# A change to a kernel

A Trainium2 kernel in Tile. Each change is traced through the code before it is run; then its result is given, and at the end why.

## The inputs

From the reference program:

~~~python
kernel_name = 'mk_decoder_postln_d1_seqx_r4_1c490b'
~~~

The reference program's inputs, by name, type and shape:

~~~text
x: float32 [16, 256, 512]
fside_S2_0: float32 [256]
ctx_2048: float32 [16, 256, 512]
L0_attn_w_norm: float32 [512]
L0_attn_W_in: float32 [2576, 512]
L0_attn_w_conv: float32 [1024, 1, 4]
L0_attn_dt_bias: float32 [16]
L0_attn_A_log: float32 [16]
L0_attn_W_h2i: float32 [1024, 16]
L0_attn_W_out: float32 [512, 1024]
L0_xattn_k: float32 [32, 512]
L0_ffn_W: float32 [512, 512]
L0_ffn_b: float32 [512]
L0_ffn_lora_A: float32 [8, 16, 512]
L0_ffn_lora_B: float32 [8, 512, 16]
L0_ffn_gate_w: float32 [8, 512]
L0_ffn_gate_b: float32 [8]
~~~

## The kernel

This version passes the check below. Parts that the changes do not touch are left out, as marked.

~~~python
from contextlib import ExitStack
import concourse.bass as bass
import concourse.tile as tile
from concourse import mybir
from concourse.masks import make_identity
from concourse._compat import with_exitstack
F32 = mybir.dt.float32
AF = mybir.ActivationFunctionType
ALU = mybir.AluOpType
AX = mybir.AxisListType
PSUM = bass.MemoryType.PSUM
P = 128
B, S, D = 16, 256, 512
KD = D // P
NTOK = B * S
DI = 1024
NI = DI // P
H1, NST = 16, 16
HT = H1 * NST // P
HH = P // NST
RMS_EPS = 1.1920929e-07
LN_EPS = 1e-05
GT = 512
TT = GT // P
GB = GT // S
NH = 8
HX = S // NH
NL = D // P
NE, R = 8, 16
ER = NE * R
def layer_norm_stats(nc, pool, nhalf, src, tag):
    st = pool.tile([P, 6], F32, tag=f"st_{tag}", name=f"st_{tag}")
    nc.vector.bn_stats(st, src)
    mv = pool.tile([P, 2], F32, tag=f"mv_{tag}", name=f"mv_{tag}")
    nc.vector.bn_aggr(mv, st)
    ve = pool.tile([P, 1], F32, tag=f"ve_{tag}", name=f"ve_{tag}")
    nc.vector.tensor_scalar_add(ve, mv[:, 1:2], LN_EPS)
    rs = pool.tile([P, 1], F32, tag=f"rs_{tag}", name=f"rs_{tag}")
    nc.gpsimd.tensor_tensor(rs, ve, nhalf[:, 0:1], ALU.pow)
    return mv, rs
# ... lines 41 to 65 left out
):
    nc = tc.nc
    const = ctx.enter_context(tc.tile_pool(name="const", bufs=1))
    ident = const.tile([P, P], F32, name="ident")
    make_identity(nc, ident)
    nhalf = const.tile([P, TT], F32, name="nhalf")
    nc.gpsimd.memset(nhalf, -0.5)
    ctx.enter_context(tc.manual_schedule())
    dram = ctx.enter_context(tc.tile_pool(name="dram", bufs=1, space=bass.MemoryType.DRAM))
    SH = S // P
    first = [dram.tile([B, P, D], F32, name=f"first{i}") for i in range(SH)]
    wp = ctx.enter_context(tc.tile_pool(name="w", bufs=1))
    big = ctx.enter_context(tc.tile_pool(name="big", bufs=2))
    q2 = ctx.enter_context(tc.tile_pool(name="q2", bufs=2))
    q3 = ctx.enter_context(tc.tile_pool(name="q3", bufs=3))
    ps_t = ctx.enter_context(tc.tile_pool(name="ps_t", bufs=2, space=PSUM))
    ps_s = ctx.enter_context(tc.tile_pool(name="ps_s", bufs=2, space=PSUM))
    def load_T(h):
        T = q2.tile([P, D], F32, tag="T", name="T")
        nc.sync.dma_start(T, toep[h])
        return T
    def load_c(h):
        cT = q3.tile([P, NL, P], F32, tag="cT", name="cT")
        nc.sync.dma_start(cT, ctxT[h].rearrange("(c p) t -> p c t", p=P))
        return cT
    def load_v(h):
        vn = q3.tile([P, D], F32, tag="vn", name="vn", bufs=1)
        sh, hs = divmod(h, P // NH)
        nc.sync.dma_start(vn, first[sh][:, hs * NH : (hs + 1) * NH, :])
        return vn
    def turned_v(vn):
        tr = ps_t.tile([P, NL, P], F32, tag="tr", name="tr")
        for lc in range(NL):
            nc.tensor.transpose(tr[:, lc, :], vn[:, lc * P : (lc + 1) * P], ident)
        vT = q2.tile([P, NL, P], F32, tag="vT", name="vT")
        nc.scalar.copy(vT, tr)
        return vT
    def new_kv():
        return big.tile([P, NL, B, NH, NH], F32, tag="big", name="kv")
    def products(vT, cT, kv, mb):
        nc.vector.tensor_tensor(
            kv[:, mb],
            vT[:, mb].rearrange("p (b i) -> p b i", i=NH).unsqueeze(2)
            .to_broadcast([P, B, NH, NH]),
            cT[:, mb].rearrange("p (b j) -> p b j", j=NH).unsqueeze(3)
            .to_broadcast([P, B, NH, NH]),
            ALU.mult,
        )
    with ExitStack() as s1:
        w1 = s1.enter_context(tc.tile_pool(name="w1", bufs=1))
        xp = s1.enter_context(tc.tile_pool(name="x1", bufs=2 * TT))
        p1 = s1.enter_context(tc.tile_pool(name="p1", bufs=1))
        p2 = s1.enter_context(tc.tile_pool(name="p2", bufs=2))
        gp = s1.enter_context(tc.tile_pool(name="gp", bufs=NI))
        ps_mm = s1.enter_context(tc.tile_pool(name="ps_mm", bufs=4, space=PSUM))
        xg = x.rearrange("b (c p) d -> (b c) p d", p=P)
        xTg = xT.rearrange("(k p) n -> p k n", p=P)
        NG = NTOK // GT
        def load_x(g):
            xs = []
            for t in range(TT):
                xt = xp.tile([P, D], F32, tag="xt", name="xt")
                nc.sync.dma_start(xt, xg[g * TT + t])
                xs.append(xt)
            return xs
        xnT = p1.tile([P, KD, GT], F32, name="xnT")
# ... lines 132 to 137 left out
        XT = p1.tile([P, 4, 2, S], F32, name="XT")
        for i in range(4):
            Xs[f"T{i + 1}"] = XT[:, i]
        def load_xT(g, queue):
            queue.dma_start(xnT, xTg[:, :, g * GT : (g + 1) * GT])
        A11, A12, A22, S3, S1, S2, S4 = range(7)
        def token_sums(eng):
            eng.tensor_tensor(Xs["T1"], Xs["12"], Xs["11"], ALU.subtract)
            eng.tensor_tensor(Xs["T2"], Xs["22"], Xs["T1"], ALU.subtract)
            eng.tensor_tensor(Xs["T3"], Xs["22"], Xs["12"], ALU.subtract)
            eng.tensor_tensor(Xs["T4"], Xs["21"], Xs["T2"], ALU.subtract)
        def weight_sums(eng, w, p):
            eng.tensor_tensor(w[:, p, S1], w[:, p, S3], w[:, p, A22], ALU.add)
            eng.tensor_tensor(w[:, p, S2], w[:, p, S1], w[:, p, A11], ALU.subtract)
            eng.tensor_tensor(w[:, p, S3], w[:, p, A11], w[:, p, S3], ALU.subtract)
            eng.tensor_tensor(w[:, p, S4], w[:, p, A12], w[:, p, S2], ALU.subtract)
        xs_next = load_x(0)
        wn = wp.tile([P, KD], F32, name="wn")
        nc.scalar.dma_start(wn, w_norm.rearrange("(k p) -> p k", p=P))
        load_xT(0, nc.scalar)
        w_xi = big.tile([P, NI // 2, 7, 2, P], F32, tag="big", name="w_xi")
        for p in range(NI // 2):
            nc.sync.dma_start(w_xi[:, p, 0:4], Wxi[:, p])
        wc = w1.tile([P, NI, 4], F32, name="wc")
        nc.scalar.dma_start(wc, w_conv.rearrange("(c p) o k -> p c (o k)", p=P))
        w_dt = w1.tile([P, KD, 2 * H1], F32, name="w_dt")
        nc.scalar.dma_start(w_dt, WdtT.rearrange("(k p) t -> p k t", p=P))
        dtb = w1.tile([P, H1], F32, name="dtb")
        nc.sync.dma_start(dtb, dt_bias.partition_broadcast(P))
        expA = w1.tile([P, H1], F32, name="expA")
        nc.sync.dma_start(expA, A_log.partition_broadcast(P))
        w_z = big.tile([P, NI // 2, 7, 2, P], F32, tag="big", name="w_z")
        for p in range(NI // 2):
            nc.sync.dma_start(w_z[:, p, 0:4], Wz[:, p])
        w_bc = w1.tile([P, 2, 7, 2, P], F32, name="w_bc")
        nc.sync.dma_start(w_bc[:, :, 0:4], Wbc)
        w_h = w1.tile([P, 2, P], F32, name="w_h")
# ... lines 175 to 180 left out
        w_o = w1.tile([P, NI, D], F32, name="w_o")
        nc.sync.dma_start(w_o, WoutT.rearrange("(c p) d -> p c d", p=P))
        xis = [p1.tile([P, GB, S + 3], F32, name=f"xi{i}") for i in range(4)]
        for t in xis:
            nc.gpsimd.memset(t[:, :, 0:3], 0.0)
        mean = w1.tile([P, 2, NST], F32, name="mean")
# ... lines 187 to 189 left out
        sel = w1.tile([P, HT, 4, 2 * H1], F32, name="sel")
        nc.gpsimd.memset(sel, 0.0)
        def bank():
            return ps_mm.tile([P, 512], F32, tag="mm", name="mm")
        def product(ps, w, p, a, b, start=False, stop=False, upon=False):
            for kc in range(2):
                nc.tensor.matmul(
                    ps,
                    w[:, p, a, kc, :],
                    Xs[b][:, kc, :],
                    start=start and kc == 0,
                    stop=stop and kc == 1,
                    skip_group_check=upon,
                )
        def first_products(w, p, third):
            al, be = [
                ps_s.tile([P, 512], F32, tag="s", name="s") if third else bank() for _ in range(2)
            ]
            product(al[:, 0:S], w, p, A11, "11", start=True)
            product(al[:, S:], w, p, S2, "T2", stop=True)
            product(be[:, 0:S], w, p, S1, "T1", start=True)
            product(be[:, S:], w, p, S3, "T3", stop=True)
            return al, be
        def first_sums(al, be, to):
            u = p2.tile([P, S], F32, tag="u", name="u", bufs=3)
            nc.scalar.copy(u, al[:, 0:S])
            nc.vector.tensor_tensor(u, u, al[:, S:], ALU.add)
            nc.vector.tensor_tensor(to[3], u, be[:, S:], ALU.add)
            nc.vector.tensor_tensor(to[3], to[3], be[:, 0:S], ALU.add)
            return u
        def last_products(al, be, w, p):
            product(al[:, 0:S], w, p, A12, "21", upon=True)
            product(be[:, 0:S], w, p, S4, "22", upon=True)
            product(be[:, S:], w, p, A22, "T4", upon=True)
        def last_sums(al, be, u, to, func):
            nc.scalar.activation(to[0], al[:, 0:S], func)
            nc.vector.tensor_tensor(to[1], u, be[:, 0:S], ALU.add)
            nc.vector.tensor_tensor(to[2], u, be[:, S:], ALU.add)
        def rms(xs):
            ss = p2.tile([P, TT], F32, tag="ss", name="ss")
            for t in range(TT):
                sq = p2.tile([P, D], F32, tag="acc", name="sq", bufs=6)
                nc.scalar.activation(sq, xs[t], AF.Square, accum_out=ss[:, t : t + 1])
            ms = p2.tile([P, TT], F32, tag="ms", name="ms")
            nc.vector.tensor_scalar(ms, ss, 1.0 / D, RMS_EPS, ALU.mult, ALU.add)
            rstd = p2.tile([P, TT], F32, tag="rstd", name="rstd")
            nc.gpsimd.tensor_tensor(rstd, ms, nhalf, ALU.pow)
            return rstd
        def along_tokens(rstd):
            ps = ps_t.tile([P, GT], F32, tag="tr", name="rt")
            for t in range(TT):
                nc.tensor.matmul(
                    ps[:, t * P : (t + 1) * P],
                    rstd[:, t : t + 1].to_broadcast([P, P]),
                    ident,
                    start=True,
                    stop=True,
                )
            return ps
        def normed(rt):
            for kc in range(KD):
                nc.vector.scalar_tensor_tensor(
                    xnT[:, kc, :], xnT[:, kc, :], wn[:, kc : kc + 1], rt, ALU.mult, ALU.mult
                )
        bcs = [P, TT, H1]
        def dt_heads():
            d32 = ps_t.tile([P, P], F32, tag="tr", name="d32")
            for kc in range(KD):
                for q in range(TT):
                    nc.tensor.matmul(
                        d32[32 * q : 32 * (q + 1), :],
                        w_dt[:, kc, :],
                        xnT[:, kc, q * P : (q + 1) * P],
                        start=(kc == 0),
                        stop=(kc == KD - 1),
                    )
            dsb = p1.tile([P, P], F32, tag="dsb", name="dsb")
            nc.scalar.copy(dsb, d32)
            return dsb
        def widened(src, ht):
            wide = p2.tile([P, TT, HH, NST], F32, tag="wide", name="wide")
            nc.gpsimd.tensor_copy(
                wide,
                src[:, :, ht * HH : (ht + 1) * HH]
                .unsqueeze(3)
                .to_broadcast([P, TT, HH, NST]),
            )
            return wide
        def small(name):
            return p1.tile(bcs, F32, tag=name, name=name)
        def decays(dsb):
            dtok = ps_t.tile([P, TT, 2 * H1], F32, tag="tr", name="dtok")
            nc.tensor.transpose(dtok.rearrange("p t h -> p (t h)"), dsb, ident)
            dt, ab, e = small("dt"), small("ab"), small("e")
            nc.vector.tensor_tensor(
                dt, dtok[:, :, 0:H1], dtb.unsqueeze(1).to_broadcast(bcs), ALU.add
            )
            nc.vector.tensor_scalar(ab, dt, -1.0, None, ALU.mult)
            nc.vector.tensor_tensor(ab, ab, dt, ALU.max)
            nc.scalar.activation(e, ab, AF.Exp, scale=-1.0)
            yield
            u1, lg = small("u1"), small("lg")
            nc.vector.tensor_scalar_add(u1, e, 1.0)
            nc.scalar.activation(lg, u1, AF.Ln)
            yield
            same = small("same")
            nc.vector.tensor_scalar(same, u1, 1.0, None, ALU.is_equal)
            nc.vector.tensor_tensor(lg, lg, same, ALU.add)
            nc.vector.tensor_scalar_add(u1, u1, -1.0)
            nc.vector.tensor_tensor(u1, u1, same, ALU.add)
            nc.vector.reciprocal(u1, u1)
            nc.vector.tensor_tensor(lg, lg, u1, ALU.mult)
            nc.vector.tensor_tensor(lg, lg, e, ALU.mult)
            nc.vector.tensor_scalar(dt, dt, 0.0, None, ALU.max)
            nc.vector.tensor_tensor(dt, dt, lg, ALU.add)
            dA = small("dA")
            nc.vector.tensor_tensor(dA, dt, expA.unsqueeze(1).to_broadcast(bcs), ALU.mult)
            nc.scalar.activation(dA, dA, AF.Exp, scale=-1.0)
            dts[:] = [dt, dA]
            wides[:] = [widened(dt, 0), widened(dA, 0)]
            yield
        dts, wides = [], []
        def spread(wide):
            ps = ps_t.tile([P, GT], F32, tag="tr", name="bc")
            for t in range(TT):
                nc.tensor.transpose(
                    ps[:, t * P : (t + 1) * P],
                    wide[:, t].rearrange("p h n -> p (h n)"),
                    ident,
                )
            return ps
# ... lines 321 to 338 left out
        heads = {}
        for g in range(NG):
# ... lines 341 to 344 left out
            else:
                Ts, cTs = [load_T(0), load_T(1)], [load_c(0), load_c(1)]
            accs, zs, silus = [], [], []
            def places(kind, p):
                if kind == "x":
                    two = [t[:, :, 3:] for t in (xis[2 * p % 4], xis[2 * p % 4 + 1])]
                    return [t[:, b, :] for t in two for b in range(GB)]
                if kind == "z":
                    two = [gp.tile([P, GT], F32, tag="zs", name="zs") for _ in range(2)]
                    zs.extend(two)
                else:
                    two = [p2.tile([P, GT], F32, tag=kind, name=kind) for _ in range(2)]
                    (Bs if kind == "b" else Cs).extend(two)
                return [t[:, b * S : (b + 1) * S] for t in two for b in range(GB)]
            Bs, Cs = [], []
            def mixed(c):
                xi = xis[c % 4]
                acc = p2.tile([P, GB, S], F32, tag="acc", name="acc", bufs=6)
                nc.vector.tensor_scalar(acc, xi[:, :, 3:], wc[:, c, 3:4], None, ALU.mult)
                for k in range(2, -1, -1):
                    nc.vector.scalar_tensor_tensor(
                        acc, xi[:, :, k : k + S], wc[:, c, k : k + 1], acc, ALU.mult, ALU.add
                    )
                accs.append(acc)
                silus.append(acc)
            def head_means(ht):
                xm = ps_t.tile([P, GT], F32, tag="tr", name="xm")
# ... lines 372 to 379 left out
                m = p2.tile([P, GT], F32, tag="acc", name="m", bufs=6)
                nc.scalar.copy(m, xm)
                return m
            def states(ht, m, dtS, dAS):
                nc.vector.tensor_tensor(m, m, dtS, ALU.mult)
                nc.vector.tensor_tensor(Bs[ht], Bs[ht], m, ALU.mult)
                for b in range(GB):
                    one = Bs[ht][:, b * S : (b + 1) * S]
                    nc.vector.tensor_tensor_scan(
                        one, dAS[:, b * S : (b + 1) * S], one, 0.0, ALU.mult, ALU.add
                    )
            def outputs(ht):
                nc.vector.tensor_tensor(Bs[ht], Bs[ht], Cs[ht], ALU.mult)
# ... lines 393 to 398 left out
            def finish_products():
                kind, p, al, be, u, to = before
                last_products(al, be, kinds[kind], p)
            def finish_sums():
                kind, p, al, be, u, to = before
                last_sums(al, be, u, to, AF.Silu if kind == "z" else AF.Copy)
                ready, silus[:] = silus[:], []
                for acc in ready:
                    nc.scalar.activation(acc, acc, AF.Silu)
                if kind == "x":
                    mixed(2 * p)
                    mixed(2 * p + 1)
                if kind == "z":
                    nc.scalar.activation(to[1], to[1], AF.Silu)
                    nc.scalar.activation(zs[2 * p + 1], zs[2 * p + 1], AF.Silu)
            for i, (kind, p) in enumerate(order):
# ... lines 415 to 423 left out
                if i == 9:
                    yps = ps_t.tile([P, GT], F32, tag="tr", name="yps")
# ... lines 426 to 435 left out
                if i == 8:
                    dAS = spread(wides[1])
                to = places(kind, p)
                u = first_sums(al, be, to)
                if before is not None:
# ... lines 441 to 449 left out
                if i == 9:
                    yT = p2.tile([P, GT], F32, tag="wide", name="yT")
                    nc.scalar.copy(yT, yps)
                before = (kind, p, al, be, u, to)
                if g == 0:
                    if i == 1:
# ... lines 456 to 458 left out
            def spread_heads(cc):
                pss = []
                for q in range(4):
                    ps = bank()
                    nc.tensor.matmul(
                        ps,
                        w_h[32 * q : 32 * (q + 1), cc, :],
                        yT[32 * q : 32 * (q + 1), :],
                        start=True,
                        stop=True,
                    )
                    pss.append(ps)
                return pss
            def gated(cc, pss):
                for q in range(4):
                    z = zs[4 * cc + q]
                    nc.vector.tensor_tensor(z, z, pss[q], ALU.mult)
            pss = spread_heads(0)
            finish_products()
            finish_sums()
            gated(0, pss)
            gated(1, spread_heads(1))
            if more:
                load_xT(g + 1, nc.sync)
            for n, t in enumerate(range(TT) if more else (0, 2, 1, 3)):
                ps = bank()
                for c in range(NI):
# ... lines 486 to 492 left out
                    if not more and n == 3 and c == 3:
                        heads["vT"] = turned_v(heads["vn"].pop(0))
                        heads["vn"] = [load_v(1)]
                if not more and n == 3:
                    heads["kv"] = new_kv()
                    for mb in range(NL):
                        products(heads["vT"], cTs[0], heads["kv"], mb)
# ... lines 500 to 510 left out
                if more and n > 0:
                    next(parts)
                if not more and n == 1:
                    heads["vn"] = [load_v(0)]
                if g == 0 and n == 0:
                    skip_bc = wp.tile([P, S], F32, name="skip_bc")
                    nc.sync.dma_start(skip_bc, skip.partition_broadcast(P))
                    w_gl = wp.tile([P, KD, NE + ER], F32, name="w_gl")
                    nc.sync.dma_start(w_gl, WglT.rearrange("(k p) e -> p k e", p=P))
                    w_f = wp.tile([P, KD, D], F32, name="w_f")
                    nc.sync.dma_start(w_f, WffnT.rearrange("(k p) o -> p k o", p=P))
                    w_lb = wp.tile([ER, D], F32, name="w_lb")
                    nc.sync.dma_start(w_lb, loraB)
                    b_bc = wp.tile([P, D], F32, name="b_bc")
                    nc.sync.dma_start(b_bc, b_ffn.partition_broadcast(P))
                    gb_bc = wp.tile([P, NE], F32, name="gb_bc")
                    nc.sync.dma_start(gb_bc, gate_b.partition_broadcast(P))
                    tri = wp.tile([P, NE, NE], F32, name="tri")
# ... lines 529 to 531 left out
                    share = wp.tile([P, P], F32, name="share")
                    nc.gpsimd.memset(share, 1.0 / D)
            if g == 1:
                for kc in range(KD):
                    own = w_f[:, kc, kc * P : (kc + 1) * P]
                    nc.vector.tensor_tensor(own, own, ident, ALU.add)
                for w, cols in ((w_f, D), (w_gl, NE + ER)):
                    ps = bank()
                    for kc in range(KD):
                        nc.tensor.matmul(
# ... lines 542 to 551 left out
    with ExitStack() as s2:
        p2 = s2.enter_context(tc.tile_pool(name="r2", bufs=2, reuse_waits="tile"))
        ps_y = s2.enter_context(
            tc.tile_pool(name="ps_y", bufs=2, space=PSUM, reuse_waits="tile")
        )
        full = [P, NL * B, NH]
        def skip_sums(h, vT, cT):
            cf = cT.rearrange("p c (b i) -> p (c b) i", i=NH)
            vf = vT.rearrange("p c (b i) -> p (c b) i", i=NH)
            sk = p2.tile(full, F32, tag="sk", name="sk")
            nc.gpsimd.tensor_tensor(
                sk,
                cf,
                skip_bc[:, h * NH : (h + 1) * NH].unsqueeze(1).to_broadcast(full),
                ALU.mult,
            )
            nc.gpsimd.tensor_tensor(sk, sk, vf, ALU.mult)
            ws = p2.tile([P, NL * B], F32, tag="ws", name="ws")
            nc.vector.tensor_reduce(ws, sk, AX.X, ALU.add)
            return ws
        def skip_and_residual(vT, cT, ws):
            cf = cT.rearrange("p c (b i) -> p (c b) i", i=NH)
            vf = vT.rearrange("p c (b i) -> p (c b) i", i=NH)
            o = p2.tile([P, NL, P], F32, tag="o", name="o")
            of = o.rearrange("p c (b i) -> p (c b) i", i=NH)
            nc.gpsimd.tensor_tensor(of, cf, ws.unsqueeze(2).to_broadcast(full), ALU.mult)
            nc.gpsimd.tensor_tensor(of, of, vf, ALU.add)
            return o
        def convolve(T, kv, lb):
            kvf = kv.rearrange("p c b j i -> p c (b j i)")
            y = ps_y.tile([P, 2, 512], F32, tag="y", name="y")
            for half in range(2):
                for mb in range(lb + 1):
                    nc.tensor.matmul(
                        y[:, half, :],
                        T[:, (lb - mb) * P : (lb - mb + 1) * P],
                        kvf[:, mb, half * 512 : (half + 1) * 512],
                        start=(mb == 0),
                        stop=(mb == lb),
                    )
            return y
        def contract(y, cT, red, lb):
            pr = p2.tile([P, P, NH], F32, tag="pr", name="pr")
            nc.vector.tensor_tensor(
                pr.rearrange("p (b j) i -> p b j i", j=NH),
                y.rearrange("p a (b j i) -> p (a b) j i", j=NH, i=NH),
                cT[:, lb].rearrange("p (b i) -> p b i", i=NH).unsqueeze(2)
                .to_broadcast([P, B, NH, NH]),
                ALU.mult,
            )
            nc.vector.tensor_reduce(red[:, lb], pr, AX.X, ALU.add)
        def centred_squares(src, total, tag):
            nm = p2.tile([P, 1], F32, tag=f"nm_{tag}", name=f"nm_{tag}")
            nc.gpsimd.tensor_scalar(nm, total, -1.0 / D, None, ALU.mult)
            sq = p2.tile([P, D], F32, tag="sq", name="sq")
            var = p2.tile([P, 1], F32, tag=f"var_{tag}", name=f"var_{tag}")
            nc.scalar.activation(sq, src, AF.Square, bias=nm, accum_out=var)
            rs = p2.tile([P, 1], F32, tag=f"rs_{tag}", name=f"rs_{tag}")
            nc.gpsimd.tensor_scalar(var, var, 1.0 / D, LN_EPS, ALU.mult, ALU.add)
            nc.gpsimd.tensor_tensor(rs, var, nhalf[:, 0:1], ALU.pow)
            return nm, rs
        def transposed(src):
            tr = ps_t.tile([P, KD, P], F32, tag="tr", name="tr")
            for kc in range(KD):
                nc.tensor.transpose(tr[:, kc, :], src[kc], ident)
            return tr
        def gates(gl, rs):
            lg = p2.tile([P, NE], F32, tag="lg", name="lg")
            nc.vector.scalar_tensor_tensor(lg, gl[:, 0:NE], rs, gb_bc, ALU.mult, ALU.add)
            nm = p2.tile([P, 1], F32, tag="nm", name="nm")
            nc.vector.tensor_reduce(nm, lg, AX.X, ALU.max, negate=True)
            ex = p2.tile([P, NE], F32, tag="ex", name="ex")
            nc.scalar.activation(ex, lg, AF.Exp, bias=nm)
            sq = [P, NE, NE]
            own = lg.unsqueeze(2).to_broadcast(sq)
            other = lg.unsqueeze(1).to_broadcast(sq)
            cmp = p2.tile([P, NE, 2, NE], F32, tag="cmp", name="cmp")
            nc.vector.tensor_tensor(cmp[:, :, 1, :], other, own, ALU.is_equal)
            nc.vector.tensor_tensor(cmp[:, :, 0, :], other, own, ALU.is_gt)
            nc.vector.tensor_tensor(cmp[:, :, 1, :], cmp[:, :, 1, :], tri, ALU.mult)
            rank = p2.tile([P, NE], F32, tag="rank", name="rank")
            nc.vector.tensor_reduce(rank, cmp, AX.XY, ALU.add)
            den = p2.tile([P, 1], F32, tag="den", name="den")
            nc.vector.scalar_tensor_tensor(
                ex, rank, 1.5, ex, ALU.is_lt, ALU.mult, accum_out=den
            )
            nc.vector.reciprocal(den, den)
            xa = p2.tile([P, NE, R], F32, tag="xa", name="xa")
            nc.vector.scalar_tensor_tensor(
                xa,
                gl[:, NE:].rearrange("p (e r) -> p e r", r=R),
                den,
                ex.unsqueeze(2).to_broadcast([P, NE, R]),
                ALU.mult,
                ALU.mult,
            )
            return xa
        def finish(h, base, rs):
            x3 = p2.tile([P, D], F32, tag="x3", name="x3")
            total = p2.tile([P, 1], F32, tag="sum_c", name="sum_c")
            nc.vector.scalar_tensor_tensor(
                x3, base, rs, b_bc, ALU.mult, ALU.add, accum_out=total
            )
            nm, rs = centred_squares(x3, total, "c")
            nb = p2.tile([P, 1], F32, tag="nb", name="nb")
            nc.gpsimd.tensor_tensor(nb, nm, rs, ALU.mult)
            res = p2.tile([P, D], F32, tag="res", name="res")
            nc.scalar.activation(res, x3, AF.Identity, bias=nb, scale=rs)
            nc.sync.dma_start(out[h * P : (h + 1) * P, :], res)
        vT_next, kv_next, vns = heads["vT"], heads["kv"], heads["vn"]
        ws_next = skip_sums(0, vT_next, cTs[0])
        last = None
        for h in range(HX + 1):
            on, nxt, ff = h < HX, h + 1 < HX, last is not None
            if on:
                T, cT, vT, kv, ws = Ts.pop(0), cTs.pop(0), vT_next, kv_next, ws_next
                red = p2.tile([P, NL, P], F32, tag="red", name="red")
                if nxt:
                    vT_next = turned_v(vns.pop(0))
                    if h + 2 < HX:
                        vns.append(load_v(h + 2))
                        cTs.append(load_c(h + 2))
                y = convolve(T, kv, 3)
            if ff:
                o_f, red_f, y0_f, cT_f = last
                contract(y0_f, cT_f, red_f, 0)
                nc.vector.tensor_tensor(o_f, o_f, red_f, ALU.add)
            if on:
                o = skip_and_residual(vT, cT, ws)
                if nxt:
                    cT_n = cTs[0]
                    kv_next = new_kv()
                    products(vT_next, cT_n, kv_next, 0)
                    products(vT_next, cT_n, kv_next, 1)
                contract(y, cT, red, 3)
            if ff:
                tr = transposed([o_f[:, lc, :] for lc in range(NL)])
                src = tr.rearrange("p c l -> p (c l)")
                sq = p2.tile([P, D], F32, tag="sq", name="sq")
                total = p2.tile([P, 1], F32, tag="sum_b", name="sum_b")
                nc.scalar.activation(sq, src, AF.Identity, accum_out=total)
                _, rs = centred_squares(src, total, "b")
                gl = ps_s.tile([P, NE + ER], F32, tag="s", name="gl")
                for kc in range(KD):
                    nc.tensor.matmul(
                        gl, o_f[:, kc, :], w_gl[:, kc, :], start=(kc == 0), stop=(kc == KD - 1)
                    )
            if on:
                y = convolve(T, kv, 2)
                if nxt:
                    products(vT_next, cT_n, kv_next, 2)
            if ff:
                xa = gates(gl, rs)
                base = ps_s.tile([P, D], F32, tag="s", name="base")
                for kc in range(KD):
                    nc.tensor.matmul(
                        base, o_f[:, kc, :], w_f[:, kc, :], start=(kc == 0), stop=False
                    )
            if on:
                contract(y, cT, red, 2)
                y = convolve(T, kv, 1)
            if nxt:
                products(vT_next, cT_n, kv_next, 3)
                ws_next = skip_sums(h + 1, vT_next, cT_n)
            if ff:
                xat = ps_s.tile([ER, P], F32, tag="s", name="xat")
                nc.tensor.transpose(xat, xa.rearrange("p e r -> p (e r)"), ident)
                xaT = p2.tile([ER, P], F32, tag="xaT", name="xaT")
                nc.scalar.copy(xaT, xat)
            if on:
                contract(y, cT, red, 1)
                y = convolve(T, kv, 0)
                if h + 2 < HX:
                    Ts.append(load_T(h + 2))
            if ff:
                nc.tensor.matmul(base, xaT, w_lb, start=False, stop=True)
                finish(h - 1, base, rs)
            last = (o, red, y, cT) if on else None
def kernel(**inputs):
    import numpy as np
    import concourse.bacc as bacc
    from concourse.bass_utils import run_bass_kernel_spmd
    a = {n: np.asarray(v) for n, v in inputs.items()}
    k = a["L0_xattn_k"]
    kpad = np.zeros((HX, P + D), k.dtype)
    kpad[:, P:] = k
    rows = np.arange(D)[None, :] - np.arange(P)[:, None]
    toep = kpad[:, np.where(rows < 0, 0, rows + P)]
    W_in = a["L0_attn_W_in"]
    def pairs(w):
        w = w.reshape(-1, 2, P, 2, 2, P).transpose(5, 0, 1, 3, 4, 2)
        return np.stack([w[:, :, 0, 0], w[:, :, 0, 1], w[:, :, 1, 1], w[:, :, 1, 0]], axis=2)
    lora_A = a["L0_ffn_lora_A"].reshape(ER, D)
    given = {
        "x": a["x"],
        "xT": a["x"].reshape(NTOK, D).T,
        "ctxT": a["ctx_2048"].reshape(B, HX, NH, D).transpose(1, 3, 0, 2).reshape(HX, D, P),
        "skip": a["fside_S2_0"],
        "toep": toep,
        "w_norm": a["L0_attn_w_norm"],
        "Wxi": pairs(W_in[DI : 2 * DI]),
        "Wz": pairs(W_in[0:DI]),
        "Wbc": pairs(W_in[2 * DI + H1 :]),
        "WdtT": W_in[2 * DI : 2 * DI + 2 * H1].T,
        "w_conv": a["L0_attn_w_conv"],
        "dt_bias": a["L0_attn_dt_bias"],
        "A_log": a["L0_attn_A_log"],
        "Wh2iT": a["L0_attn_W_h2i"].T,
        "WoutT": a["L0_attn_W_out"].T,
        "WffnT": a["L0_ffn_W"].T,
        "b_ffn": a["L0_ffn_b"],
        "WglT": np.concatenate([a["L0_ffn_gate_w"], lora_A], axis=0).T,
        "gate_b": a["L0_ffn_gate_b"],
        "loraB": a["L0_ffn_lora_B"].transpose(0, 2, 1).reshape(ER, D),
    }
    nc = bacc.Bacc("TRN2", target_bir_lowering=False, num_devices=1)
    arrays, args = {}, []
    for name, v in given.items():
        v = np.ascontiguousarray(v)
        arrays[f"in_{name}"] = v
        args.append(
            nc.dram_tensor(f"in_{name}", v.shape, mybir.dt.from_np(v.dtype), kind="ExternalInput").ap()
        )
    args.append(nc.dram_tensor("out_0", (NTOK, D), F32, kind="ExternalOutput").ap())
    with tile.TileContext(nc) as tc:
        decoder_kernel(tc, *args)
    r = run_bass_kernel_spmd(nc, [arrays], core_ids=[0])
    got = r.results[0]["out_0"].reshape(HX, B, NH, D)
    return np.ascontiguousarray(got.transpose(1, 0, 2, 3)).reshape(B, S, D)
~~~

## The check

Each version is built for the chip and then run in the instruction-level simulator with its race detector on. The run must end, and the outputs must be finite and agree with the reference within bounds. A version can fail by a data race, a semaphore race, a deadlock, NaN or inf, wrong values, a read of memory that it has not written, or a refusal by the build. The simulator fills memory that was never written with NaN and refuses most reads of bytes that still belong to an earlier tile. Tile gives a tile its slot at its first write; tiles of one tag take their slots in the order in which the code first writes them, while other ready work may be reordered; a deadlock over slots is found when the kernel is built.

## Change 1, to the kernel above

~~~diff
--- before.py
+++ after.py
@@ -27,6 +27,16 @@
 HX = S // NH
 NL = D // P
 NE, R = 8, 16
+HP = P // 2
+BLOCKS_IN, SWAPPED_IN = (2, 1, 0, 3), (1, 3)
+BLOCKS_OUT, SWAPPED_OUT = (0, 3, 2, 1), (2, 3)
+PLACE = {0: (0, 0), 2: (0, 1), 3: (1, 0), 1: (1, 1)}
+PAIRS = ((2, 0), (3, 0), (3, 1), (2, 1), (3, 2), (1, 0))
+QUADRANTS = (
+    (0, 0, 0), (3, 1, 0), (0, 0, 1), (3, 1, 1),
+    (2, 0, 0), (1, 1, 0), (2, 0, 1), (1, 1, 1),
+    (3, 0, 0), (2, 1, 0), (1, 0, 1), (0, 1, 1),
+)
 ER = NE * R
 def layer_norm_stats(nc, pool, nhalf, src, tag):
     st = pool.tile([P, 6], F32, tag=f"st_{tag}", name=f"st_{tag}")
@@ -80,13 +90,16 @@
     q3 = ctx.enter_context(tc.tile_pool(name="q3", bufs=3))
     ps_t = ctx.enter_context(tc.tile_pool(name="ps_t", bufs=2, space=PSUM))
     ps_s = ctx.enter_context(tc.tile_pool(name="ps_s", bufs=2, space=PSUM))
+    NQ, BQ = 4, B // 4
     def load_T(h):
-        T = q2.tile([P, D], F32, tag="T", name="T")
+        both = big.tile([P, NQ * NL * BQ * NH * NH + 10 * P], F32, tag="big", name="kv")
+        kv, T = both[:, 0 : NQ * NL * BQ * NH * NH], both[:, NQ * NL * BQ * NH * NH :]
+        T = T.rearrange("p (k l) -> p k l", l=P)
         nc.sync.dma_start(T, toep[h])
-        return T
+        return kv.rearrange("p (q k b j i) -> p q (k b) j i", q=NQ, k=NL, j=NH, i=NH), T
     def load_c(h):
-        cT = q3.tile([P, NL, P], F32, tag="cT", name="cT")
-        nc.sync.dma_start(cT, ctxT[h].rearrange("(c p) t -> p c t", p=P))
+        cT = q3.tile([P, NQ, 6, BQ * NH], F32, tag="cT", name="cT")
+        nc.sync.dma_start(cT, ctxT[h])
         return cT
     def load_v(h):
         vn = q3.tile([P, D], F32, tag="vn", name="vn", bufs=1)
@@ -95,20 +108,20 @@
         return vn
     def turned_v(vn):
         tr = ps_t.tile([P, NL, P], F32, tag="tr", name="tr")
-        for lc in range(NL):
-            nc.tensor.transpose(tr[:, lc, :], vn[:, lc * P : (lc + 1) * P], ident)
-        vT = q2.tile([P, NL, P], F32, tag="vT", name="vT")
-        nc.scalar.copy(vT, tr)
+        for k, blk in enumerate(BLOCKS_IN):
+            nc.tensor.transpose(tr[:, k, :], vn[:, blk * P : (blk + 1) * P], ident)
+        vT = q2.tile([P, NQ, NL, BQ * NH], F32, tag="vT", name="vT")
+        nc.scalar.copy(
+            vT.rearrange("p q k t -> p k q t"), tr.rearrange("p k (q t) -> p k q t", q=NQ)
+        )
         return vT
-    def new_kv():
-        return big.tile([P, NL, B, NH, NH], F32, tag="big", name="kv")
-    def products(vT, cT, kv, mb):
-        nc.vector.tensor_tensor(
-            kv[:, mb],
-            vT[:, mb].rearrange("p (b i) -> p b i", i=NH).unsqueeze(2)
-            .to_broadcast([P, B, NH, NH]),
-            cT[:, mb].rearrange("p (b j) -> p b j", j=NH).unsqueeze(3)
-            .to_broadcast([P, B, NH, NH]),
+    def products(vT, cT, kv, q):
+        full = [P, NL * BQ, NH, NH]
+        return nc.vector.tensor_tensor(
+            kv[:, q],
+            vT[:, q].rearrange("p k (b i) -> p (k b) i", i=NH).unsqueeze(2).to_broadcast(full),
+            cT[:, q, 0:NL].rearrange("p k (b j) -> p (k b) j", j=NH).unsqueeze(3)
+            .to_broadcast(full),
             ALU.mult,
         )
     with ExitStack() as s1:
@@ -343,7 +356,7 @@
             if more:
                 xs_next = load_x(g + 1)
             else:
-                Ts, cTs = [load_T(0), load_T(1)], [load_c(0), load_c(1)]
+                cTs = [load_c(0), load_c(1)]
             accs, zs, silus = [], [], []
             def places(kind, p):
                 if kind == "x":
@@ -437,6 +450,9 @@
                     dAS = spread(wides[1])
                 to = places(kind, p)
                 u = first_sums(al, be, to)
+                if i == 9:
+                    yT = p2.tile([P, GT], F32, tag="wide", name="yT")
+                    nc.scalar.copy(yT, yps)
                 if before is not None:
                     finish_sums()
                 if i == 7:
@@ -447,9 +463,6 @@
                     outputs(1)
                     if more:
                         rstd = rms(xs_next)
-                if i == 9:
-                    yT = p2.tile([P, GT], F32, tag="wide", name="yT")
-                    nc.scalar.copy(yT, yps)
                 before = (kind, p, al, be, u, to)
                 if g == 0:
                     if i == 1:
@@ -475,8 +488,8 @@
                     nc.vector.tensor_tensor(z, z, pss[q], ALU.mult)
             pss = spread_heads(0)
             finish_products()
+            gated(0, pss)
             finish_sums()
-            gated(0, pss)
             gated(1, spread_heads(1))
             if more:
                 load_xT(g + 1, nc.sync)
@@ -494,9 +507,8 @@
                         heads["vT"] = turned_v(heads["vn"].pop(0))
                         heads["vn"] = [load_v(1)]
                 if not more and n == 3:
-                    heads["kv"] = new_kv()
-                    for mb in range(NL):
-                        products(heads["vT"], cTs[0], heads["kv"], mb)
+                    for q in range(NQ):
+                        products(heads["vT"], cTs[0], kvs[0][0], q)
                 if more and n == 1:
                     parts = decays(dt_heads())
                 r = xs[t]
@@ -512,6 +524,7 @@
                     next(parts)
                 if not more and n == 1:
                     heads["vn"] = [load_v(0)]
+                    kvs = [load_T(0), load_T(1)]
                 if g == 0 and n == 0:
                     skip_bc = wp.tile([P, S], F32, name="skip_bc")
                     nc.sync.dma_start(skip_bc, skip.partition_broadcast(P))
@@ -533,8 +546,14 @@
                     nc.gpsimd.memset(share, 1.0 / D)
             if g == 1:
                 for kc in range(KD):
-                    own = w_f[:, kc, kc * P : (kc + 1) * P]
-                    nc.vector.tensor_tensor(own, own, ident, ALU.add)
+                    blk = BLOCKS_OUT[kc]
+                    own = w_f[:, kc, blk * P : (blk + 1) * P]
+                    if blk in SWAPPED_OUT:
+                        for a, b in ((0, HP), (HP, 0)):
+                            half = own[:, a : a + HP]
+                            nc.vector.tensor_tensor(half, half, ident[:, b : b + HP], ALU.add)
+                    else:
+                        nc.vector.tensor_tensor(own, own, ident, ALU.add)
                 for w, cols in ((w_f, D), (w_gl, NE + ER)):
                     ps = bank()
                     for kc in range(KD):
@@ -554,52 +573,98 @@
         ps_y = s2.enter_context(
             tc.tile_pool(name="ps_y", bufs=2, space=PSUM, reuse_waits="tile")
         )
-        full = [P, NL * B, NH]
-        def skip_sums(h, vT, cT):
-            cf = cT.rearrange("p c (b i) -> p (c b) i", i=NH)
-            vf = vT.rearrange("p c (b i) -> p (c b) i", i=NH)
+        full = [P, NQ * NL * BQ, NH]
+        def skip_sums(h, kv):
             sk = p2.tile(full, F32, tag="sk", name="sk")
+            own = kv.rearrange("p q k j i -> p (q k) (j i)")[:, :, 0 : NH * NH : NH + 1]
             nc.gpsimd.tensor_tensor(
                 sk,
-                cf,
+                own,
                 skip_bc[:, h * NH : (h + 1) * NH].unsqueeze(1).to_broadcast(full),
                 ALU.mult,
             )
-            nc.gpsimd.tensor_tensor(sk, sk, vf, ALU.mult)
-            ws = p2.tile([P, NL * B], F32, tag="ws", name="ws")
-            nc.vector.tensor_reduce(ws, sk, AX.X, ALU.add)
+            return sk
+        def skip_sum(sk):
+            ws = p2.tile([P, NQ, NL * BQ], F32, tag="ws", name="ws")
+            nc.vector.tensor_reduce(ws.rearrange("p q k -> p (q k)"), sk, AX.X, ALU.add)
             return ws
-        def skip_and_residual(vT, cT, ws):
-            cf = cT.rearrange("p c (b i) -> p (c b) i", i=NH)
-            vf = vT.rearrange("p c (b i) -> p (c b) i", i=NH)
-            o = p2.tile([P, NL, P], F32, tag="o", name="o")
-            of = o.rearrange("p c (b i) -> p (c b) i", i=NH)
-            nc.gpsimd.tensor_tensor(of, cf, ws.unsqueeze(2).to_broadcast(full), ALU.mult)
-            nc.gpsimd.tensor_tensor(of, of, vf, ALU.add)
+        def skip_and_residual(vT, cT, ws, behind):
+            t = p2.tile([P, NQ, NL * BQ, NH], F32, tag="sk", name="t")
+            shape = [P, NQ, NL * BQ, NH]
+            ins = nc.gpsimd.tensor_tensor(
+                t,
+                cT[:, :, 0:NL].rearrange("p q k (b j) -> p q (k b) j", j=NH),
+                ws.unsqueeze(3).to_broadcast(shape),
+                ALU.mult,
+            )
+            if behind is not None:
+                wait_for(ins, behind)
+            t = t.rearrange("p q (k b) j -> p q k (b j)", k=NL)
+            o = p2.tile([P, NQ, NL, BQ * NH], F32, tag="o", name="o")
+            nc.gpsimd.tensor_tensor(o[:, :, 0:2], t[:, :, 2:4], vT[:, :, 2:4], ALU.add)
+            for a, b in ((0, HP), (HP, 0)):
+                nc.gpsimd.tensor_tensor(
+                    o[b : b + HP, :, 2:4],
+                    t[a : a + HP, :, 0:2],
+                    vT[a : a + HP, :, 0:2],
+                    ALU.add,
+                )
             return o
-        def convolve(T, kv, lb):
-            kvf = kv.rearrange("p c b j i -> p c (b j i)")
-            y = ps_y.tile([P, 2, 512], F32, tag="y", name="y")
-            for half in range(2):
-                for mb in range(lb + 1):
-                    nc.tensor.matmul(
-                        y[:, half, :],
-                        T[:, (lb - mb) * P : (lb - mb + 1) * P],
-                        kvf[:, mb, half * 512 : (half + 1) * 512],
-                        start=(mb == 0),
-                        stop=(mb == lb),
-                    )
-            return y
-        def contract(y, cT, red, lb):
+        def wait_for(ins, other):
+            tc.add_manual_dep(
+                ins.ins,
+                other.ins.name,
+                mybir.DependencyInfo(
+                    mybir.DependencyClass.Sync, mybir.DependencyReason.DATA
+                ),
+                reason="order",
+            )
+        def new_y():
+            return ps_y.tile([P, 2, 2, NL * BQ * NH * NH // 4], F32, tag="y", name="y")
+        def upper(y, kv, T, q):
+            begun = set()
+            for n, (lb, mb) in enumerate(PAIRS):
+                bank, pos = PLACE[lb]
+                nc.tensor.matmul(
+                    y[:, bank, pos, :],
+                    T[:, n, :],
+                    kv[:, q, BLOCKS_IN.index(mb) * BQ : (BLOCKS_IN.index(mb) + 1) * BQ]
+                    .rearrange("p b j i -> p (b j i)"),
+                    start=bank not in begun,
+                    stop=n in (3, 5),
+                    skip_group_check=True,
+                )
+                begun.add(bank)
+        def diagonal(ys, kv, T, q):
+            def quadrant(y, q, lb, r, c):
+                bank, pos = PLACE[lb]
+                k = BLOCKS_IN.index(lb)
+                rows, cols = slice(r * HP, (r + 1) * HP), slice(c * HP, (c + 1) * HP)
+                return nc.tensor.matmul(
+                    y[cols, bank, pos, :],
+                    T[rows, len(PAIRS) + lb, cols],
+                    kv[rows, q, k * BQ : (k + 1) * BQ].rearrange("p b j i -> p (b j i)"),
+                    start=False,
+                    stop=False,
+                    skip_group_check=True,
+                )
+            before = [[quadrant(y, q + n, *e) for e in QUADRANTS[:8]] for n, y in enumerate(ys)]
+            for n, y in enumerate(ys):
+                for e in QUADRANTS[8:]:
+                    wait_for(quadrant(y, q + n, *e), before[n][-1])
+        def contract(y, cT, red, q):
             pr = p2.tile([P, P, NH], F32, tag="pr", name="pr")
+            shape = [P, 2, 2, BQ, NH, NH]
             nc.vector.tensor_tensor(
-                pr.rearrange("p (b j) i -> p b j i", j=NH),
-                y.rearrange("p a (b j i) -> p (a b) j i", j=NH, i=NH),
-                cT[:, lb].rearrange("p (b i) -> p b i", i=NH).unsqueeze(2)
-                .to_broadcast([P, B, NH, NH]),
+                pr.rearrange("p (m k b j) i -> p m k b j i", m=2, k=2, j=NH),
+                y.rearrange("p k m (b j i) -> p m k b j i", j=NH, i=NH),
+                cT[:, q, 2:6].rearrange("p (m k) (b i) -> p m k b i", m=2, i=NH).unsqueeze(4)
+                .to_broadcast(shape),
                 ALU.mult,
             )
-            nc.vector.tensor_reduce(red[:, lb], pr, AX.X, ALU.add)
+            nc.vector.tensor_reduce(
+                red[:, q].rearrange("p k t -> p (k t)"), pr, AX.X, ALU.add
+            )
         def centred_squares(src, total, tag):
             nm = p2.tile([P, 1], F32, tag=f"nm_{tag}", name=f"nm_{tag}")
             nc.gpsimd.tensor_scalar(nm, total, -1.0 / D, None, ALU.mult)
@@ -658,94 +723,121 @@
             res = p2.tile([P, D], F32, tag="res", name="res")
             nc.scalar.activation(res, x3, AF.Identity, bias=nb, scale=rs)
             nc.sync.dma_start(out[h * P : (h + 1) * P, :], res)
-        vT_next, kv_next, vns = heads["vT"], heads["kv"], heads["vn"]
-        ws_next = skip_sums(0, vT_next, cTs[0])
+        vT_next, vns = heads["vT"], heads["vn"]
+        sk_next = skip_sums(0, kvs[0][0])
+        ws_next = skip_sum(sk_next)
+        vT_after = turned_v(vns.pop(0))
+        vns.append(load_v(2))
+        cTs.append(load_c(2))
         last = None
         for h in range(HX + 1):
             on, nxt, ff = h < HX, h + 1 < HX, last is not None
             if on:
-                T, cT, vT, kv, ws = Ts.pop(0), cTs.pop(0), vT_next, kv_next, ws_next
-                red = p2.tile([P, NL, P], F32, tag="red", name="red")
-                if nxt:
-                    vT_next = turned_v(vns.pop(0))
-                    if h + 2 < HX:
-                        vns.append(load_v(h + 2))
-                        cTs.append(load_c(h + 2))
-                y = convolve(T, kv, 3)
+                (kv, T), cT, vT, ws = kvs.pop(0), cTs.pop(0), vT_next, ws_next
+                red = p2.tile([P, NQ, NL, BQ * NH], F32, tag="red", name="red")
+                y0 = new_y()
+                upper(y0, kv, T, 0)
             if ff:
-                o_f, red_f, y0_f, cT_f = last
-                contract(y0_f, cT_f, red_f, 0)
-                nc.vector.tensor_tensor(o_f, o_f, red_f, ALU.add)
-            if on:
-                o = skip_and_residual(vT, cT, ws)
-                if nxt:
-                    cT_n = cTs[0]
-                    kv_next = new_kv()
-                    products(vT_next, cT_n, kv_next, 0)
-                    products(vT_next, cT_n, kv_next, 1)
-                contract(y, cT, red, 3)
-            if ff:
-                tr = transposed([o_f[:, lc, :] for lc in range(NL)])
+                o_f, red_f, y_f, cT_f = last
+                contract(y_f, cT_f, red_f, 3)
+                o_l = p2.tile([P, NL, P], F32, tag="ol", name="ol")
+                nc.vector.tensor_tensor(
+                    o_l.rearrange("p k (q t) -> p k q t", q=NQ),
+                    o_f.rearrange("p q k t -> p k q t"),
+                    red_f.rearrange("p q k t -> p k q t"),
+                    ALU.add,
+                )
+                tr = transposed([o_l[:, lc, :] for lc in range(NL)])
                 src = tr.rearrange("p c l -> p (c l)")
                 sq = p2.tile([P, D], F32, tag="sq", name="sq")
                 total = p2.tile([P, 1], F32, tag="sum_b", name="sum_b")
                 nc.scalar.activation(sq, src, AF.Identity, accum_out=total)
                 _, rs = centred_squares(src, total, "b")
+            behind = None
+            if nxt:
+                kv_n, cT_n, vT_next = kvs[0][0], cTs[0], vT_after
+                products(vT_next, cT_n, kv_n, 0)
+                behind = products(vT_next, cT_n, kv_n, 1)
+            if on:
+                y1 = new_y()
+                upper(y1, kv, T, 1)
+                diagonal((y0, y1), kv, T, 0)
+                o = skip_and_residual(vT, cT, ws, behind)
+                contract(y0, cT, red, 0)
+                contract(y1, cT, red, 1)
+            if ff:
                 gl = ps_s.tile([P, NE + ER], F32, tag="s", name="gl")
                 for kc in range(KD):
                     nc.tensor.matmul(
-                        gl, o_f[:, kc, :], w_gl[:, kc, :], start=(kc == 0), stop=(kc == KD - 1)
+                        gl, o_l[:, kc, :], w_gl[:, kc, :], start=(kc == 0), stop=(kc == KD - 1)
                     )
-            if on:
-                y = convolve(T, kv, 2)
-                if nxt:
-                    products(vT_next, cT_n, kv_next, 2)
-            if ff:
-                xa = gates(gl, rs)
                 base = ps_s.tile([P, D], F32, tag="s", name="base")
                 for kc in range(KD):
                     nc.tensor.matmul(
-                        base, o_f[:, kc, :], w_f[:, kc, :], start=(kc == 0), stop=False
+                        base, o_l[:, kc, :], w_f[:, kc, :], start=(kc == 0), stop=False
                     )
+                xa = gates(gl, rs)
+            if nxt:
+                products(vT_next, cT_n, kv_n, 2)
+                products(vT_next, cT_n, kv_n, 3)
+                sk_next = skip_sums(h + 1, kv_n)
             if on:
-                contract(y, cT, red, 2)
-                y = convolve(T, kv, 1)
-            if nxt:
-                products(vT_next, cT_n, kv_next, 3)
-                ws_next = skip_sums(h + 1, vT_next, cT_n)
+                y2, y3 = new_y(), new_y()
+                upper(y2, kv, T, 2)
+                upper(y3, kv, T, 3)
             if ff:
                 xat = ps_s.tile([ER, P], F32, tag="s", name="xat")
                 nc.tensor.transpose(xat, xa.rearrange("p e r -> p (e r)"), ident)
                 xaT = p2.tile([ER, P], F32, tag="xaT", name="xaT")
                 nc.scalar.copy(xaT, xat)
             if on:
-                contract(y, cT, red, 1)
-                y = convolve(T, kv, 0)
-                if h + 2 < HX:
-                    Ts.append(load_T(h + 2))
+                diagonal((y2, y3), kv, T, 2)
+                contract(y2, cT, red, 2)
             if ff:
                 nc.tensor.matmul(base, xaT, w_lb, start=False, stop=True)
                 finish(h - 1, base, rs)
-            last = (o, red, y, cT) if on else None
+            if nxt:
+                ws_next = skip_sum(sk_next)
+            if h + 2 < HX:
+                vT_after = turned_v(vns.pop(0))
+                kvs.append(load_T(h + 2))
+                if h + 3 < HX:
+                    vns.append(load_v(h + 3))
+                    cTs.append(load_c(h + 3))
+            last = (o, red, y3, cT) if on else None
 def kernel(**inputs):
     import numpy as np
     import concourse.bacc as bacc
     from concourse.bass_utils import run_bass_kernel_spmd
     a = {n: np.asarray(v) for n, v in inputs.items()}
     k = a["L0_xattn_k"]
+    def places(blk, swapped):
+        return blk * P + (np.arange(P) + (HP if blk in swapped else 0)) % P
     kpad = np.zeros((HX, P + D), k.dtype)
     kpad[:, P:] = k
-    rows = np.arange(D)[None, :] - np.arange(P)[:, None]
-    toep = kpad[:, np.where(rows < 0, 0, rows + P)]
+    lags = np.stack(
+        [
+            places(lb, SWAPPED_OUT)[None, :] - places(mb, SWAPPED_IN)[:, None]
+            for lb, mb in PAIRS + tuple((i, i) for i in range(NL))
+        ],
+        axis=1,
+    )
+    toep = kpad[:, np.where(lags < 0, 0, lags + P)]
+    order_in = np.concatenate([places(i, SWAPPED_IN) for i in range(NL)])
+    rows_out = np.concatenate([places(i, SWAPPED_OUT) for i in BLOCKS_OUT])
+    ctx = a["ctx_2048"].reshape(4, B // 4, HX, NH, D)
+    blocks = [places(i, SWAPPED_IN) for i in BLOCKS_IN]
+    blocks += [places(i, SWAPPED_OUT) for i in BLOCKS_OUT[2:]]
+    ctxT = np.stack([ctx[..., i] for i in blocks]).transpose(3, 5, 1, 0, 2, 4)
     W_in = a["L0_attn_W_in"]
     def pairs(w):
         w = w.reshape(-1, 2, P, 2, 2, P).transpose(5, 0, 1, 3, 4, 2)
         return np.stack([w[:, :, 0, 0], w[:, :, 0, 1], w[:, :, 1, 1], w[:, :, 1, 0]], axis=2)
     lora_A = a["L0_ffn_lora_A"].reshape(ER, D)
     given = {
-        "x": a["x"],
+        "x": a["x"][..., order_in],
         "xT": a["x"].reshape(NTOK, D).T,
-        "ctxT": a["ctx_2048"].reshape(B, HX, NH, D).transpose(1, 3, 0, 2).reshape(HX, D, P),
+        "ctxT": ctxT.reshape(HX, P, 4, 6, B // 4 * NH),
         "skip": a["fside_S2_0"],
         "toep": toep,
         "w_norm": a["L0_attn_w_norm"],
@@ -757,10 +849,10 @@
         "dt_bias": a["L0_attn_dt_bias"],
         "A_log": a["L0_attn_A_log"],
         "Wh2iT": a["L0_attn_W_h2i"].T,
-        "WoutT": a["L0_attn_W_out"].T,
-        "WffnT": a["L0_ffn_W"].T,
+        "WoutT": a["L0_attn_W_out"].T[:, order_in],
+        "WffnT": a["L0_ffn_W"].T[rows_out],
         "b_ffn": a["L0_ffn_b"],
-        "WglT": np.concatenate([a["L0_ffn_gate_w"], lora_A], axis=0).T,
+        "WglT": np.concatenate([a["L0_ffn_gate_w"], lora_A], axis=0).T[rows_out],
         "gate_b": a["L0_ffn_gate_b"],
         "loraB": a["L0_ffn_lora_B"].transpose(0, 2, 1).reshape(ER, D),
     }
~~~

### Trace

1. Hunks in order.
- Constants: block orders, `PLACE`, `PAIRS`, `QUADRANTS`.
- `load_T` takes a "big" tile holding kv (4096 fp32) and T (1280); `cT` becomes [P,4,6,32].
- `turned_v` permutes blocks; `products` goes by batch quarter q.
- `load_T` moves to n == 1; the `yT` copy and `gated(0, pss)` move up.
- The identity add on `w_f` is permuted.
- Skip path rewritten on GpSimd; `upper`, `diagonal` (64×64 tiles), `contract` on ps_y "y".
- Head loop reordered, new tag "ol"; host layouts permuted.

2. Space. The "big" tile is 5376×4 = 21504 B; `w_xi` is 4·7·2·128·4 = 28672 B, so slots do not grow. `cT` grows 1 KiB × 3; the q2 tag "T" (4 KiB) goes. "ol" adds 4 KiB in phase 2. `y` is 2·2·256 fp32 = 4 KiB, two banks as before.

3. Phase 1 moves. `yT` at i == 9: `yps` is allocated above, its matmuls sit in left-out lines 426 to 435, above the new place. `gated(0, pss)` touches `zs[0..3]`. Does it run before their Silu? With NI//2 = 4 pairs, the last `finish_sums` for a z pair touches `zs[2p]`, `zs[2p+1]`; for p = 3 these are 6 and 7. `order` is left out and is not guessed at; the printed lines show no fault. Also left out: head_means, partly.

4. "big" slots. `load_T(0)`, `load_T(1)` at the last group, n == 1, take the slots of `w_xi` and `w_z`, whose readers (`product`) are all earlier. In the loop, `load_T(h+2)` comes at the end of trip h, after `diagonal((y2, y3), …)` and after `skip_sums` of head h (trip h−1). The slot is free without a cycle. `kv_n` is written by `products` q = 0..3 before `skip_sums(h+1)` reads it.

5. "cT", 3 slots. c0, c1, c2 are loaded before the loop. `load_c(3)` at the end of trip 0 needs c0's slot; c0's last reader is `contract(y_f, cT_f, red_f, 3)` in trip 1, written later than the load. Is this a cycle? The load sits on the sync queue and blocks what follows there: `finish(0)`'s store in trip 1, which comes after that contract. The contract needs y3, `red`, `pr`, none from later sync work. Trip 1 opens with `upper(y0)`, whose "y" slot is y2's, released by `contract(y2…)` in trip 0. The passing loop had the same lag (`load_c(h+2)` ahead of `contract(y0_f, cT_f…)`), and the trace here shows the wait ends.

6. "y", 2 slots. Trip h: y0 takes y2's slot; y1 takes the old y3's, freed by the first contract; y2, y3 take y0, y1 after `contract(…0)`, `contract(…1)`, both earlier in the code. PE order: upper(y0), transposes of `o_l`, upper(y1): `o_l` needs only DVE work and the previous `o`. "s": `gl`, `base`, then `xat` takes `gl`'s slot after `gates`. "vT" 2 slots: `vT_after` (h+2) needs head h's slot, last read by `skip_and_residual` in trip h. "sk": sk(h+1) and `t` alternate; `t` in trip h follows `skip_sum`. `vns` pops match loads up to h+2 = 31. No cycle found.

7. Written-bits in `upper`. Bank 0 holds lb 0, 2; bank 1 holds lb 3, 1. n=0 (2,0) starts bank 0, pos 1; n=1 (3,0) starts bank 1, pos 0; n=2, 4 add to lb 3; n=3 adds to lb 2; n=5 (1,0) finds bits clear and overwrites pos 1. This is the idiom the Trainium skill, "PSUM — Partial Sum Buffer", allows: one start per bank, disjoint columns. lb 0 (bank 0, pos 0) is first written by (0,0,0) on partitions 0–63 and (0,0,1) on 64–127, bits clear, so overwritten; (0,1,1) then adds.

8. Row tiles and banks. The same page says different row tiles may not write one bank at once; queue order is not enough. First four quadrants: row 0 to bank 0, row 1 to bank 1. Next four: lb 2 row 0 to bank 0, lb 1 row 1 to bank 1. Consistent. The last four reverse: (3,0,0) row 0 to bank 1, (2,1,0) row 1 to bank 0, each with `wait_for(…, before[n][-1])`, a Sync edge on the last earlier matmul of that tile; matmuls complete in program order, so all eight are done. Among the last four, row 0 goes to bank 1 only, row 1 to bank 0 only. The two tiles of `ys` are in different banks. `upper` to the first quadrants: full-array writes followed by tile writes into the same bank with no wait. The measured hazard is between row tiles of one tiling mode; a full-array matmul uses rows 0–63 too and (3,1,0) shares rows 64–127 with it. This pair is the least closed one.

9. Skipped quadrants. lb 0: no swaps, (1,0) has negative lags. lb 1: input swapped, rows 0–63 are channels 64–127, columns 0–63 low: (0,0) is zero; listed are (1,0), (1,1), (0,1). lb 2: output swapped: (1,1) is high input to low output, zero; listed (0,0), (0,1), (1,0). lb 3: both swapped: (0,1) zero; listed (1,0), (1,1), (0,0). `PAIRS` covers all six mb < lb.

10. Layouts. `x` and `WoutT` columns use `order_in`, so `vn` block i is `places(i, SWAPPED_IN)`; `vT` k and `ctxT` slots 0–3 follow (2, 1s, 0, 3s). `contract` reads slots 2:6 = 0, 3s, then out blocks 2s, 1. `y` as (m = pos, k = bank) gives lb 0, 3, 2, 1. Block 3 is swapped both ways, so slot 3 serves. `red` order is `BLOCKS_OUT`. `o[0:2]` takes in-slots 2, 3 (0, 3s); `o[2:4]` takes slots 0, 1 with halves exchanged: block 2 becomes swapped, block 1 unswapped. `rows_out` matches. Identity: row p of a swapped block is channel (p+64)%128; column c < 64 gets `ident[:, 64+c]`, one at p = c+64. Right. Host transposes give (HX, P, q, slot, b, j). The diagonal of kv, step 9 over (j i), is c_i·v_i; times `skip_bc` it is the old `sk`.

11. Legality. The GpSimd add writes partitions 64–127 from inputs at 0–63; both inputs start alike, and starts are multiples of 32. The Trainium skill does not say that an output offset is refused. GpSimd reads `t` written by the previous GpSimd instruction; the dependency is tracked through the tile. `contract` views have five free dims: `pr` merges fully; `y` merges to (m, k, 256); `cT` steps m 64, k 32, b 8, j 0, i 1 merge to three. Does the builder merge, and do the three shapes stay compatible? No printed line decides it. `wait_for` is defined before its first call.

12. Weighing. Slots, written-bits and layouts all close. What stays open is a possible builder refusal in step 11 and the unwaited full-to-tile writes in step 8; neither is shown to fail. The riskiest new access is the cross-row-tile write of `QUADRANTS[8:]`, closed by `wait_for(quadrant(y, q + n, *e), before[n][-1])`. The forecast is a pass.

Verdict before the run: it passes the check (chance of passing: 62 in 100).

### Result

The version failed with a data race.

~~~text
PsumBankConflict: PSUM bank conflict (core 0): PE WRITE(y_4692) and the earlier PE WRITE(y_4692) both use PSUM bank 5, partitions 0-31, and nothing orders them: the earlier instruction is PE instruction #1850 and engine PE is only synchronized with PE instructions through #1828. PSUM collision: two Tensor Engine matmuls from different row tiles (stationary operands at SBUF partitions 64 and 0, tiling mode 64x64) write the same PSUM bank quadrant (partitions 0-63 and 0-63) without ordering. The PE array runs different row tiles of one tiling mode concurrently; on trn2 this is NRT error 1004 (PSUM_COLLISION) at 4 or more fp32 columns per matmul and silently wrong sums at 1-2 columns.
Prior Instruction I-4713 :  PE Matmult out=[dt.float32@y_4692_set+768:[[1024, 64], [1, 256]]] in=[dt.float32@kv_4607_set+344320:[[5376, 64], [1, 256]], dt.float32@kv_4607_set+349056:[[5376, 64], [1, 64]]] start_tensor_calc=False stop_tensor_calc=False tile_size=(64, 64) tile_position=(64, 0) 
Current Instruction I-4724 :  PE Matmult out=[dt.float32@y_4692_set+512:[[1024, 64], [1, 256]]] in=[dt.float32@kv_4607_set+768:[[5376, 64], [1, 256]], dt.float32@kv_4607_set+5248:[[5376, 64], [1, 64]]] start_tensor_calc=False stop_tensor_calc=False tile_size=(64, 64) tile_position=(0, 0) 
~~~

## Trying a fix

The prior write, out +768 with stationary rows 64–127, is `(1, 1, 0)` of `QUADRANTS`; the current one, out +512 with rows 0–63, is `(3, 0, 0)`. Both fill bank 1 of that y tile on partitions 0–63. The 64x64 row tiles may run together, and PE is synchronized only through #1828, short of #1850. So the `wait_for` in `diagonal`, a Sync edge from PE to PE, produced no completion wait; the last four quadrants reverse the row-to-bank assignment. The slip recurs at `(2, 1, 0)`, `(1, 0, 1)` and `(0, 1, 1)`. A repair must leave one 64-row tile per bank without a wait. In every block one column half uses both row halves: contract it over all 128 rows. The four remaining quadrants keep row 0 in bank 0 and row 1 in bank 1; zero quadrants stay skipped.

~~~diff
--- before.py
+++ after.py
@@ -34,7 +34,6 @@
 PAIRS = ((2, 0), (3, 0), (3, 1), (2, 1), (3, 2), (1, 0))
 QUADRANTS = (
-    (0, 0, 0), (3, 1, 0), (0, 0, 1), (3, 1, 1),
-    (2, 0, 0), (1, 1, 0), (2, 0, 1), (1, 1, 1),
-    (3, 0, 0), (2, 1, 0), (1, 0, 1), (0, 1, 1),
+    (0, None, 1), (2, None, 0), (1, None, 1), (3, None, 0),
+    (0, 0, 0), (2, 0, 1), (1, 1, 0), (3, 1, 1),
 )
 ER = NE * R
@@ -640,6 +639,7 @@
                 bank, pos = PLACE[lb]
                 k = BLOCKS_IN.index(lb)
-                rows, cols = slice(r * HP, (r + 1) * HP), slice(c * HP, (c + 1) * HP)
-                return nc.tensor.matmul(
+                rows = slice(0, P) if r is None else slice(r * HP, (r + 1) * HP)
+                cols = slice(c * HP, (c + 1) * HP)
+                nc.tensor.matmul(
                     y[cols, bank, pos, :],
                     T[rows, len(PAIRS) + lb, cols],
@@ -649,8 +649,8 @@
                     skip_group_check=True,
                 )
-            before = [[quadrant(y, q + n, *e) for e in QUADRANTS[:8]] for n, y in enumerate(ys)]
-            for n, y in enumerate(ys):
-                for e in QUADRANTS[8:]:
-                    wait_for(quadrant(y, q + n, *e), before[n][-1])
+            for part in (QUADRANTS[:4], QUADRANTS[4:]):
+                for n, y in enumerate(ys):
+                    for e in part:
+                        quadrant(y, q + n, *e)
         def contract(y, cT, red, q):
             pr = p2.tile([P, P, NH], F32, tag="pr", name="pr")
~~~

Every 64-row tile at rows 0–63 now writes bank 0 and every one at 64–127 bank 1. Eight matmuls cover the same twelve nonzero quadrants; block 0 is still written once per output element over clear bits. The new 128x64 mode beside 64x64 resembles the full-array writes before them, which drew no message. Risks are that mode's check and a fault hidden later, such as the partition-shifting Pool adds. A pass is more likely than not. Chance of passing: 72 in 100.

The patched version passed the check.

The run confirms that the sharing named is gone; the patched version was not run on a chip. It cures the fault with the zero quadrants still skipped. Four products now take all 128 rows, each in place of two 64-row tiles that wrote the same elements. "A repair must leave one 64-row tile per bank without a wait" is too strong as a demand on every repair, since a completion wait would also serve. In "block 0 is still written once" the word "still" is wrong: the patch makes it once, but before it `(0, 0, 1)` and `(0, 1, 1)` both wrote partitions 64–127.

## Why change 1 failed

The Trainium skill, "PSUM — Partial Sum Buffer", gives the deciding rule: software must synchronise different row tiles that write one bank. Within one tile, Tile adds nothing beyond queue order between two TensorE accesses to a bank, and the only added guard was an edge between two matmuls. The original `convolve` used no row tiles, so queue order was enough there.

On a chip, an overlap at 256 columns raises error 1004. Ten matmuls stand between this pair, so whether they overlap is unclear (not run).

The trace in hindsight. Step 8 found the hazard and closed it wrongly: "a Sync edge on the last earlier matmul of that tile; matmuls complete in program order, so all eight are done". Completion order helps only once a wait or an explicit drain shows that matmul complete. The step assumed that `add_manual_dep` produces such a wait. The printed call shows both ends to be return values of `quadrant`, that is two TensorE instructions, and the same step had just said that queue order is not enough there. Step 12 repeated the closure.

Step 8 ranked the full-array `upper` writes before the first quadrants as "the least closed" pair. The patched version keeps full-height writes ahead of the 64-row tiles, as it keeps the step 11 operands. The run refused neither, which settles nothing about the chip. The counts in steps 2, 7 and 9 hold on recount.

To carry over. When a change makes matmuls from different row tiles of one tiling mode write the same PSUM bank quadrant, give each row tile its own bank, or check that a completion wait, such as one routed through another engine's read of the earlier result, or an explicit drain stands between them. A manual dependency whose two ends are both matmuls should not be counted as that wait.
